# A change to a kernel

A Trainium2 kernel in raw Bass. Each change is traced through the code before it is run; then its result is given, and at the end why.

## The inputs

From the reference program:

~~~python
kernel_name = 'mk_gnn_preln_d4_gnn_r8_570dd1'
~~~

The reference program's inputs, by name, type and shape:

~~~text
x: float32 [6250, 64]
src: int32 [206250]
dst: int32 [206250]
edge_attr_32: float32 [206250, 32]
edge_attr_64: float32 [206250, 64]
L0_gnn_beta: float32 [1]
L1_gnn_eps: float32 [1]
L1_gnn_W1: float32 [64, 128]
L1_gnn_b1: float32 [128]
L1_gnn_gamma1: float32 [128]
L1_gnn_beta1: float32 [128]
L1_gnn_W2: float32 [128, 64]
L1_gnn_b2: float32 [64]
L1_gnn_gamma2: float32 [64]
L1_gnn_beta2: float32 [64]
L2_gnn_W_e: float32 [160, 64]
L2_gnn_b_e: float32 [64]
L2_gnn_W_v: float32 [128, 64]
L2_gnn_b_v: float32 [64]
~~~

## The kernel

This version passes the check below. Parts that the changes do not touch are left out, as marked.

~~~python
import numpy as np
import concourse.bass as bass
from concourse import mybir
from contextlib import ExitStack
F32 = mybir.dt.float32
I32 = mybir.dt.int32
I16 = mybir.dt.int16
F16 = mybir.dt.float16
ALU = mybir.AluOpType
ACT = mybir.ActivationFunctionType
AX = mybir.AxisListType
N, E, D = 6250, 206250, 64
D_EDGE = 32
P = 128
NT = -(-N // P)
NPAD = P * NT
NROWS = NPAD + P
G = 14
C = -(-E // (P * G))
PART = 8
NS = 4
GROUPS = C // NS
T = C * G
EC = G * P
W = 64
NO_NODE = 16384
MAX_PASSES = N // W + 1
BIG = 1.0e30
LN_EPS = BN_EPS = 1e-5
ROW0 = D + 2
ST0 = 2 * D + 3
S_DEN, S_MAX, S_EA, S_DEG = D, D + 1, D + 2, 2 * D + 2
NQ = -(-NPAD // 512)
PAIRS = T // 2
CP = G // 2
PW = 12
PH = PW // 2
CR = 4
CU = 4
CW = W + PW
NB = 224
# ... lines 42 to 48 stand in the diff
    with ctx:
        def sb(name, shape, dt=F32):
            return ctx.enter_context(nc.sbuf_tensor(name, shape, dt))
        def ps(name, shape):
            return ctx.enter_context(nc.psum_tensor(name, shape, F32))
        def sem(name):
            return ctx.enter_context(nc.semaphore(name))
        def dram(name, shape, dt=F32):
            return nc.dram_tensor(name, shape, dt, kind="Internal").ap()
        h0_rows = dram("h0_rows", (NPAD, ROW0))
        h_rows = [dram(f"h_rows{i}", (NPAD, D)) for i in range(3)]
        win_rows = [dram(f"win_rows{i}", (NROWS, D)) for i in range(2)]
        state0 = dram("state0", (NROWS, ST0))
        sums = [dram(f"sums{i}", (NROWS, D)) for i in range(3)]
        span_d = dram("span_d", (C, 2))
        rel_rows = dram("rel_rows", (C, EC), I16)
        pair_d = dram("pair_d", (2, PAIRS))
        edge_counts = dram("edge_counts", (P, NROWS * NT), F16)
        x = sb("x", [P, NT, D])
        h = sb("h", [P, NT, D])
        h_flat = h[:, :, :].rearrange("p t f -> p (t f)")
        tmp = sb("tmp", [P, NT, D])
        arena = sb("arena", [P, NT * ST0])
        state = arena[:, :].rearrange("p (t f) -> p t f", f=ST0)
        cat = arena[:, 0:NT * 2 * D].rearrange("p (t f) -> p t f", f=2 * D)
        y1t = arena[:, 0:NPAD]
        hT = sb("hT", [P, NPAD])
        ident = sb("ident", [P, P])
        halves = sb("halves", [P, D])
        dense = sb("dense", [1, 1], I32)
        tests = sb("tests", [1, 8])
        col = sb("col", [P, 8, NT])
        w1_sb = sb("w1_sb", [D, 2 * D])
        w2_sb = sb("w2_sb", [2 * D, D])
        wsd_sb = sb("wsd_sb", [D + 1, 2 * D])
        wv_sb = sb("wv_sb", [2 * D, D])
        bv_sb = sb("bv_sb", [P, D])
        par = sb("par", [P, 8])
        bn1 = sb("bn1", [P, NQ, 6])
        bna = sb("bna", [P, 8])
        src_sb = sb("src_sb", [P, T + (NS - 1) * G], I32)
        dcol = sb("dcol", [P, T])
        iota_row = sb("iota_row", [P, 2, W])
        iota_col = sb("iota_col", [P, 2])
        base0 = sb("base0", [1, C], I32)
        base = sb("base", [1, C], I32)
        spans = sb("spans", [P, C, 2])
        stat = sb("stat", [P, 8])
        stat2 = sb("stat2", [P, 2 * CP])
        passes = sb("passes", [1, 2], I32)
        idx = sb("idx", [P, NS, G], I32)
        g = sb("g", [P, NS, G, ROW0])
# ... lines 101 to 106 stand in the diff
        drow = sb("drow", [W, 2, EC], I16)
        ea = sb("ea", [P, 2, G, D + 1])
        win = sb("win", [W + D_EDGE, 2, D])
        sc = sb("sc", [P, 2, 4, G])
        st_in = sb("st_in", [W, ST0])
        st_out = sb("st_out", [W, ST0])
        mrg = sb("mrg", [W, 2, 8])
        rel16 = weighted[:, :, :].rearrange("p g w -> p (g w)").bitcast(I16)[:, 0:EC]
        key, key_next, src_row = hT[:, 0:T], hT[:, T:2 * T], hT[:, 2 * T:3 * T]
        pair_min, pair_max = h_flat[:, 0:PAIRS + 2], h_flat[0:1, PAIRS + 2:2 * PAIRS + 2]
        offset = h_flat[0:1, 2 * PAIRS + 2:3 * PAIRS + 2].bitcast(I32)
        quotient, dst, place = (edge_space[:, i * T:(i + 1) * T] for i in range(3))
        iota_wide, offset_f = edge_space[:, 3 * T:3 * T + PW * NT], edge_space[0:1, 3 * T + 600:3 * T + 600 + PAIRS]
        one16 = tmp[:, :, :].rearrange("p t f -> p (t f)").bitcast(F16)
# ... lines 121 to 131 stand in the diff
                  for space in (arena[:, 0:NB * NT // 2], edge_space[:, 0:NB * NT // 2])]
        ps_x = ps("ps_x", [P, 16, W])
        ps_t = ps("ps_t", [P, 16, P])
        ps_ab = ps("ps_ab", [P, 2, 512])
        ps_a, ps_b = ps_ab[:, 0, :], ps_ab[:, 1, :]
        turned = ps_t[:, :, :].rearrange("p a b -> p (a b)")[:, 0:G * W].rearrange("p (g w) -> p g w", w=W)
        pair_banks = [ps_t[:, 0:8, :].rearrange("p (b x) c -> p b (x c)", b=2),
                      ps_t[:, 8:16, :].rearrange("p (b x) c -> p b (x c)", b=2),
                      ps_x[:, :, :].rearrange("p (b x) c -> p b (x c)", b=2), ps_ab[:, :, :]]
        banks = [ps_t[:, 4 * i:4 * i + 4, :].rearrange("p a b -> p (a b)") for i in range(4)]
        def iota_rows():
            return iota_row[:, 1, :].rearrange("p (o w) -> p o w", o=1).to_broadcast([P, G, W])
        def per_edge(a):
            return a.rearrange("p (g o) -> p g o", o=1).to_broadcast([P, G, W])
        def per_node(a):
            return a.rearrange("p (t o) -> p t o", o=1).to_broadcast([P, NT, D])
        def node_rows(table, width):
            return table[0:NPAD, 0:width].rearrange("(p t) f -> p t f", t=NT)
        s_load = sem("s_load")
        s_vec = sem("s_vec")
        s_act = sem("s_act")
        s_pool = sem("s_pool")
        s_pe = sem("s_pe")
        s_store = sem("s_store")
        s_spans = sem("s_spans")
        s_pairs = sem("s_pairs")
        s_tail = sem("s_tail")
        c_made, c_counted, c_copied = sem("c_made"), sem("c_counted"), sem("c_copied")
        c_stored = sem("c_stored")
        d_loaded = [sem("d_loaded0"), sem("d_loaded1")]
        d_split, d_parts, d_product, d_copied = sem("d_split"), sem("d_parts"), sem("d_product"), sem("d_copied")
        d_rows, d_added = sem("d_rows"), sem("d_added")
        d_fetched, d_gathered = sem("d_fetched"), sem("d_gathered")
        counts = {}
        def bump(which, ins, by=1):
            ins.then_inc(which, by)
            counts[which.name] = counts.get(which.name, 0) + by
            return counts.get(which.name, 0)
        def at(which):
            return counts.get(which.name, 0)
        def link(eng, ins):
            eng.wait_ge(s_vec, bump(s_vec, ins))
        with nc.Block() as block:
            @block.sync
            def _(sp):
                def load(dst, src):
                    bump(s_load, sp.dma_start(dst, src), 16)
                load(x[:, :, :], x_in.rearrange("(p t) f -> p t f", t=NT))
                load(src_sb[:, 0:T], src_c)
                load(arena[:, 0:T].bitcast(I32), dst_c)
                load(hT[0:C, 0:EC].bitcast(I32), dst_r)
                with nc.allow_non_contiguous_dma("a value per partition"):
                    load(par[:, 0:1], b1.rearrange("(p o) -> p o", o=1))
                    load(par[:, 1:2], gamma1.rearrange("(p o) -> p o", o=1))
# ... lines 186 to 212 left out
            def _(dve):
                dve.memset(ea[:, :, :, D:D + 1], 1.0)
                dve.memset(wsd_sb[D:D + 1, 0:D], 0.0)
                dve.memset(src_sb[:, T:T + (NS - 1) * G], 0)
                link(dve, dve.memset(tmp[:, :, :], 0.0))
                dve.wait_ge(s_load, at(s_load))
        with nc.Block() as block:
            @block.vector
            def _(dve):
                dst, dstf, real = hT[0:C, 0:EC].bitcast(I32), hT[0:C, 2048:2048 + EC], hT[0:C, 4096:4096 + EC]
                link(dve, dve.tensor_copy(dstf, dst))
                link(dve, dve.tensor_reduce(stat[0:C, 0:1], dstf, AX.X, ALU.min))
                link(dve, dve.tensor_scalar(real, dstf, float(N), None, ALU.is_lt))
                link(dve, dve.tensor_tensor(real, dstf, real, ALU.mult))
                link(dve, dve.tensor_reduce(stat[0:C, 2:3], real, AX.X, ALU.max))
                link(dve, dve.tensor_tensor(stat[0:C, 1:2], stat[0:C, 2:3], stat[0:C, 0:1], ALU.subtract))
                counts["spans known"] = at(s_vec)
                link(dve, dve.tensor_scalar(rel16[0:C, :], dstf, stat[0:C, 0:1], None, ALU.subtract))
                counts["rows relative"] = at(s_vec)
                pairs = [v.rearrange("c (q e) -> c q e", q=CP) for v in (dstf, real)]
                link(dve, dve.tensor_reduce(stat2[0:C, 0:CP], pairs[0], AX.X, ALU.min))
                link(dve, dve.tensor_scalar(stat2[0:C, 0:CP], stat2[0:C, 0:CP], float(N), None, ALU.min))
                link(dve, dve.tensor_reduce(stat2[0:C, CP:2 * CP], pairs[1], AX.X, ALU.max))
# ... lines 236 to 243 left out
                link(dve, dve.tensor_copy(dcol[:, 0:T], arena[:, 0:T].bitcast(I32)))
                link(dve, dve.tensor_tensor(
                    dcol[:, 0:T].rearrange("p (c g) -> p c g", g=G),
                    dcol[:, 0:T].rearrange("p (c g) -> p c g", g=G),
                    spans[:, :, 0:1].to_broadcast([P, C, G]), ALU.subtract))
            @block.sync
            def _(sp):
                sp.wait_ge(s_vec, counts["spans known"])
                sp.dma_start(span_d, stat[0:C, 0:2]).then_inc(s_store, 16)
                sp.wait_ge(s_store, 16)
                sp.dma_start(spans[:, :, :], span_d.rearrange("(o c) f -> o c f", o=1)
                             .to_broadcast([P, C, 2])).then_inc(s_spans, 16)
                sp.wait_ge(s_vec, counts["rows relative"])
                sp.dma_start(rel_rows[0:C, :], rel16[0:C, :]).then_inc(s_store, 16)
                sp.wait_ge(s_vec, counts["pairs known"])
                for i in range(2):
                    sp.dma_start(pair_d[i:i + 1, :].rearrange("o (c q) -> (o c) q", q=CP),
                                 stat2[0:C, i * CP:(i + 1) * CP]).then_inc(s_store, 16)
                sp.wait_ge(s_store, 64)
                counts[s_store.name] = 64
                sp.dma_start(pair_min[:, 0:PAIRS], pair_d[0:1, :].to_broadcast([P, PAIRS])).then_inc(s_pairs, 16)
# ... lines 265 to 270 left out
        with nc.Block() as block:
# ... lines 272 to 278 left out
            def _(sp):
# ... lines 280 to 285 left out
                sp.dma_start(edge_counts[:, N * NT:NPAD * NT],
                             onehot[:, :, :, :].rearrange("p s g w -> p (s g w)").bitcast(F16)
# ... lines 288 to 294 left out
        def layernorm_relu():
            mean, var = col[:, 0, :], col[:, 1, :]
            squares = hT[:, 0:NT * D].rearrange("p (t f) -> p t f", f=D)
# ... lines 298 to 315 left out
        def transpose_nodes(rows, width, to):
            first, done = at(s_pe), at(s_vec)
            by_node = to.rearrange("f (p t) -> f t p", t=NT)
            starts = list(range(0, NT, 4))
            with nc.Block() as block:
                @block.tensor
                def _(pe):
                    for n, t0 in enumerate(starts):
                        if n >= 2:
                            pe.wait_ge(s_vec, done + n - 1)
                        for t in range(t0, min(t0 + 4, NT)):
                            last = pe.transpose(banks[n % 2][0:width, (t - t0) * P:(t - t0 + 1) * P],
                                                rows[:, t, :], ident[:, :])
                        bump(s_pe, last)
# ... lines 330 to 338 left out
        def project(weights, rows_in, to, bias, gamma, shift, width, stats):
            pe0, act0 = at(s_pe), at(s_act)
            mv, scale = bna[0:width, 0:2], bna[0:width, 2:3]
            with nc.Block() as block:
# ... lines 343 to 351 left out
                def _(act):
                    for q in range(NQ):
                        n = min(512, NPAD - 512 * q)
                        act.wait_ge(s_pe, pe0 + q + 1)
                        bump(s_act, act.activation(to[:, 512 * q:512 * q + n], banks[q % 2][0:width, 0:n],
                                                   ACT.Identity, bias=bias))
                @block.vector
                def _(dve):
                    for q in range(NQ):
                        n = min(512, N - 512 * q)
                        dve.wait_ge(s_act, act0 + q + 1)
                        link(dve, dve.bn_stats(stats[0:width, q, :], to[:, 512 * q:512 * q + n]))
# ... lines 364 to 366 left out
            with nc.Block() as block:
# ... lines 368 to 376 left out
                def _(act):
                    bump(s_act, act.activation(scale, scale, ACT.Sqrt))
                    act.wait_ge(s_vec, counts["affine"])
                    bump(s_act, act.activation(to, to, ACT.Relu, scale=scale, bias=bna[0:width, 4:5]))
# ... lines 381 to 394 left out
        e = {name: sem("e_" + name) for name in (
# ... lines 396 to 398 left out
            "state", "new_top", "pair", "scales", "scaled", "merged", "stored")}
# ... lines 400 to 403 left out
        def start_counts(eng, *names):
            for name in names:
                eng.sem_inc(e[name], START[name])
# ... lines 407 to 420 left out
        def over_windows(one_pass):
            start_windows()
            n = nc.values_load(passes[0:1, 1:2], min_val=1, max_val=MAX_PASSES)
# ... lines 424 to 431 left out
        def gather_chunks(pool, table, width):
            with pool.Fori(0, GROUPS) as i:
                for j in range(NS):
# ... lines 435 to 437 left out
                    pool.sem_inc(e["gathering"], 1)
                    for t in range(G):
                        pool.indirect_dma_start(
                            g[:, j, t, 0:width], None, table,
                            bass.IndirectOffsetOnAxis(ap=idx[:, j, t:t + 1], axis=0)
# ... lines 443 to 445 left out
        def take_sources(dve, k, j):
            dve.wait_ge(e["summed"], done("summed", k - NS))
            dve.tensor_copy(idx[:, j, :], src_sb[:, bass.ds(k * G, G)]).then_inc(e["idx"], 1)
        def window_of(eng, k):
            return eng.value_load(base[0:1, bass.ds(k, 1)], min_val=0, max_val=N)
        def attention_pass():
            def loads(i, j):
                return i * (NS * 8) + j // 2 * 16 + 16
            def over_chunks(eng, step):
                with eng.Fori(0, GROUPS - 1) as i:
                    for j in range(NS):
                        step(i, j, True)
                for j in range(NS):
                    step(GROUPS - 1, j, j < NS - 1)
            with nc.Block() as block:
# ... lines 461 to 464 left out
                def _(sp):
                    def load_destinations(k, s):
                        sp.wait_ge(e["hot"], done("hot", k - 2))
                        sp.sem_inc(e["loading"], 1)
                        sp.dma_start(drow[:, s, :], rel_rows[bass.ds(k, 1), :]
                                     .to_broadcast([W, EC])).then_inc(e[f"rel{s}"], 16)
                    def load_window(k, s):
                        window = window_of(sp, k)
                        sp.wait_ge(e["dst"], done("dst", k - 2))
                        sp.sem_inc(e["loading"], 1)
                        sp.dma_start(win[0:W, s, :], win_rows[0][bass.ds(window, W), :]
                                     ).then_inc(e[f"win{s}"], 16)
                    def load_attributes(k, s):
                        sp.wait_ge(e["attr_summed"], done("attr_summed", k - 2))
                        sp.sem_inc(e["loading"], 1)
                        sp.dma_start(ea[:, s, :, 0:D], ea64_c[bass.ds(k, 1), :, :, :]
                                     .rearrange("o p g f -> (o p) g f")).then_inc(e[f"attr{s}"], 16)
                    def step(i, j, more):
                        k, s = i * NS + j, j % 2
                        rows = state0[bass.ds(window_of(sp, k), W), :]
# ... lines 485 to 491 left out
                        sp.sem_inc(e["loading"], 1)
                        sp.dma_start(rows, st_out[:, :]).then_inc(e["stored"], 16)
                        sp.wait_ge(e["stored"], k * 16 + 16)
                        sp.sem_inc(e["loading"], 1)
# ... lines 496 to 501 left out
                    over_chunks(sp, step)
                @block.tensor
                def _(pe):
                    start_counts(pe, "dst", "summed", "attr_summed", "turned")
                    def spread_rows(i, j):
# ... lines 507 to 510 left out
                        for t in range(G):
                            last = pe.matmul(ps_x[:, t, :], lhs[0:W, s, t * P:(t + 1) * P],
                                             win[0:W, s, :], start=True, stop=True)
                        last.then_inc(e["dst"], 1)
                    def spread_scores(i, j):
# ... lines 516 to 518 left out
                        pe.sem_inc(e["spreading"], 1)
                        for t in range(G):
                            last = pe.transpose(ps_t[0:W, t, :], sc[:, s, 0, t:t + 1].to_broadcast([P, W]),
                                                ident[:, :])
                            if t + 1 in (PART, G):
                                last.then_inc(e["spread"], 1)
                    def step(i, j, more):
                        k, s = i * NS + j, j % 2
                        for t in range(G):
                            if t in (0, PART):
                                pe.wait_ge(e["p"], k * 2 + (1 if t == 0 else 2))
                                pe.sem_inc(e["turning"], 1)
                            last = pe.transpose(turned[:, t, :], off_window[:, s, t * P:(t + 1) * P],
                                                ident[0:W, 0:W])
                        last.then_inc(e["turned"], 1)
# ... lines 534 to 537 left out
                        for t in range(G):
                            last = pe.matmul(ps_a[0:W, 0:D + 1], weighted[:, t, :], g[:, j, t, 0:D + 1],
                                             start=(t == 0), stop=(t == G - 1))
                        last.then_inc(e["summed"], 1)
# ... lines 542 to 545 left out
                        for t in range(G):
                            last = pe.matmul(ps_b[0:W, 0:D + 1], onehot[:, s, t, :], ea[:, s, t, :],
                                             start=(t == 0), stop=(t == G - 1))
                        last.then_inc(e["attr_summed"], 1)
                    spread_rows(0, 0)
                    spread_scores(0, 0)
                    over_chunks(pe, step)
                @block.vector
                def _(dve):
                    start_counts(dve, "hot", "merged", "score", "product")
                    def one_hots(i, j):
# ... lines 557 to 559 left out
                        dve.tensor_scalar(lhs[0:W, s, :], drow[:, s, :], iota_col[0:W, 1:2], None,
                                          ALU.is_equal)
# ... lines 562 to 576 left out
                    def maxima(i, j):
                        k, s = i * NS + j, j % 2
                        for n, (t0, t1) in enumerate(((0, PART), (PART, G))):
                            part = off_window[:, s, t0 * P:t1 * P].rearrange("w (g p) -> w g p", p=P)
# ... lines 581 to 583 left out
                            dve.sem_inc(e["reducing"], 1)
                            dve.tensor_tensor_reduce(
                                out=part, in0=ps_t[0:W, t0:t1, :], in1=part, scale=1.0,
# ... lines 587 to 592 left out
                    def step(i, j, more):
# ... lines 594 to 596 left out
                        dve.tensor_tensor(onehot[:, s, :, :], per_edge(dcol[:, bass.ds(k * G, G)]),
                                          iota_rows(), ALU.is_equal).then_inc(e["columns"], 1)
# ... lines 599 to 608 left out
                        dve.tensor_tensor(mrg[:, s, 3:4], mrg[:, s, 0:1], mrg[:, s, 1:2],
                                          ALU.subtract).then_inc(e["pair"], 1)
# ... lines 611 to 629 left out
                    over_chunks(dve, step)
                @block.scalar
                def _(act):
                    start_counts(act, "weighted")
                    with act.Fori(0, GROUPS) as i:
                        for j in range(NS):
                            k, s = i * NS + j, j % 2
                            act.wait_ge(e["minus_top"], k + 1)
                            for t0, t1 in ((0, PART), (PART, G)):
                                part = off_window[:, s, t0 * P:t1 * P]
                                act.activation(part, part, ACT.Exp, bias=mrg[:, s, 6:7]).then_inc(e["p"], 1)
# ... lines 641 to 643 left out
                            act.wait_ge(e["pair"], k + 1)
                            act.activation(mrg[:, s, 4:6], mrg[:, s, 2:4], ACT.Exp).then_inc(e["scales"], 1)
        def is_dense(eng):
            return eng.value_load(dense[0:1, 0:1], min_val=0, max_val=1)
        def sum_pass(table, total):
            with nc.Block() as block:
# ... lines 650 to 654 left out
                def _(pe):
                    with pe.If(is_dense(pe) == 0):
                        start_counts(pe, "summed")
                        with pe.Fori(0, GROUPS) as i:
                            for j in range(NS):
# ... lines 660 to 663 left out
                                for t in range(G):
                                    last = pe.matmul(ps_a[0:W, 0:D], onehot[:, j % 2, t, :], g[:, j, t, 0:D],
                                                     start=(t == 0), stop=(t == G - 1))
                                last.then_inc(e["summed"], 1)
                @block.vector
                def _(dve):
                    with dve.If(is_dense(dve) == 0):
# ... lines 671 to 673 left out
                        with dve.Fori(0, GROUPS) as i:
                            for j in range(NS):
# ... lines 676 to 678 left out
                                dve.tensor_tensor(onehot[:, j % 2, :, :], per_edge(dcol[:, bass.ds(k * G, G)]),
                                                  iota_rows(), ALU.is_equal).then_inc(e["hot"], 1)
# ... lines 681 to 690 left out
        def add_window(act, total, k):
            rows = total[bass.ds(window_of(act, k), W), :]
# ... lines 693 to 696 left out
        def message_pass():
            with nc.Block() as block:
# ... lines 699 to 702 left out
                def _(sp):
                    with sp.Fori(0, GROUPS) as i:
                        for j in range(NS):
# ... lines 706 to 708 left out
                            sp.sem_inc(e["loading"], 1)
                            sp.dma_start(drow[:, j % 2, :], rel_rows[bass.ds(k, 1), :]
                                         .to_broadcast([W, EC])).then_inc(e[f"rel{j % 2}"], 16)
                            sp.wait_ge(e["dst"], done("dst", k - 2))
                            sp.sem_inc(e["loading"], 1)
                            sp.dma_start(lhs[W:W + D_EDGE, j % 2, :], ea32_t[:, bass.ds(k * EC, EC)]
                                         ).then_inc(e[f"attr{j % 2}"], 16)
                            sp.dma_start(win[0:W, j % 2, :], win_rows[1][bass.ds(window, W), :]
                                         ).then_inc(e[f"win{j % 2}"], 16)
                @block.tensor
                def _(pe):
                    start_counts(pe, "dst", "summed")
                    with pe.Fori(0, GROUPS) as i:
                        for j in range(NS):
                            k = i * NS + j
                            pe.wait_ge(e["hot"], done("hot", k))
                            pe.wait_ge(e[f"attr{j % 2}"], i * (NS * 8) + j // 2 * 16 + 16)
                            pe.wait_ge(e[f"win{j % 2}"], i * (NS * 8) + j // 2 * 16 + 16)
                            pe.wait_ge(e["score"], done("score", k - 1))
                            for t in range(G):
                                last = pe.matmul(ps_x[:, t, :], lhs[:, j % 2, t * P:(t + 1) * P],
                                                 win[:, j % 2, :], start=True, stop=True)
                            last.then_inc(e["dst"], 1)
                            pe.wait_ge(e["p"], k + 1)
                            pe.wait_ge(e["merged"], done("merged", k - 1))
                            for t in range(G):
                                last = pe.matmul(ps_a[0:W, 0:D], onehot[:, j % 2, t, :], weighted[:, t, :],
                                                 start=(t == 0), stop=(t == G - 1))
                            last.then_inc(e["summed"], 1)
                @block.vector
                def _(dve):
                    start_counts(dve, "hot", "merged", "score")
                    for k in range(NS - 1):
                        take_sources(dve, k, k)
                    with dve.Fori(0, GROUPS) as i:
                        for j in range(NS):
                            k = i * NS + j
                            take_sources(dve, k + (NS - 1), (j + NS - 1) % NS)
                            dve.wait_ge(e["summed"], done("summed", k - 1))
                            dve.tensor_tensor(onehot[:, j % 2, :, :], per_edge(dcol[:, bass.ds(k * G, G)]),
                                              iota_rows(), ALU.is_equal)
                            dve.wait_ge(e[f"rel{j % 2}"], i * (NS * 8) + j // 2 * 16 + 16)
                            dve.tensor_scalar(lhs[0:W, j % 2, :], drow[:, j % 2, :], iota_col[0:W, 1:2], None,
                                              ALU.is_equal).then_inc(e["hot"], 1)
                            dve.wait_ge(e[f"rows{j}"], i * (16 * G) + 16 * G)
                            dve.wait_ge(e["dst"], done("dst", k))
                            dve.tensor_tensor(weighted[:, :, :], g[:, j, :, 0:D], ps_x[:, 0:G, :],
                                              ALU.add).then_inc(e["score"], 1)
                            dve.wait_ge(e["state"], k * 16 + 16)
                            dve.wait_ge(e["summed"], done("summed", k))
                            dve.tensor_tensor(st_out[:, 0:D], st_in[:, 0:D], ps_a[0:W, 0:D],
                                              ALU.add).then_inc(e["merged"], 1)
                @block.scalar
                def _(act):
                    with act.Fori(0, GROUPS) as i:
                        for j in range(NS):
                            k = i * NS + j
                            rows = sums[1][bass.ds(window_of(act, k), W), :]
                            act.dma_start(st_in[:, 0:D], rows).then_inc(e["state"], 16)
                            act.wait_ge(e["score"], done("score", k))
                            act.activation(weighted[:, :, :], weighted[:, :, :], ACT.Relu
                                           ).then_inc(e["p"], 1)
# ... lines 771 to 776 stand in the diff
                pool.iota(iota_wide, pattern=[[1, PW * NT]], base=0, channel_multiplier=0,
                          allow_small_or_imprecise_dtypes=True).then_inc(s_pool, 1)
            @block.vector
            def _(dve):
                first, second, third = pair_min[:, 0:PAIRS], pair_min[:, 1:PAIRS + 1], pair_min[:, 2:PAIRS + 2]
                link(dve, dve.memset(pair_min[:, PAIRS:PAIRS + 2], float(N)))
                def test(place, left, right, most):
                    n = left.shape[-1]
                    link(dve, dve.tensor_tensor(offset_f[:, 0:n], left, right, ALU.subtract))
                    link(dve, dve.tensor_reduce(tests[:, place:place + 1], offset_f[:, 0:n], AX.X, ALU.max))
                    link(dve, dve.tensor_scalar(tests[:, place:place + 1], tests[:, place:place + 1],
                                                float(most), None, ALU.subtract))
                test(0, second[0:1, :], first[0:1, :], PW)
                test(1, pair_max, first[0:1, :], PW - 1)
                test(2, pair_max, second[0:1, :], 0)
                test(3, pair_max, third[0:1, :], -1)
                chunk_ends = pair_min[0:1, CP:PAIRS + 1:CP]
                test(4, chunk_ends, pair_min[0:1, 0:PAIRS:CP], W)
                link(dve, dve.tensor_copy(tests[:, 5:6], first[0:1, 0:1]))
                link(dve, dve.tensor_reduce(tests[:, 6:7], tests[:, 0:6], AX.X, ALU.max))
                link(dve, dve.tensor_scalar(tests[:, 6:7], tests[:, 6:7], 0.0, None, ALU.is_le))
                link(dve, dve.tensor_copy(dense[:, :], tests[:, 6:7]))
                link(dve, dve.tensor_tensor(
                    offset_f.rearrange("o (c q) -> o c q", q=CP),
                    first[0:1, :].rearrange("o (c q) -> o c q", q=CP),
                    spans[0:1, :, 0:1].to_broadcast([1, C, CP]), ALU.subtract))
                link(dve, dve.tensor_scalar(offset_f, offset_f, 0.0, float(W), ALU.max, ALU.min))
                link(dve, dve.tensor_copy(offset, offset_f))
                whole = quotient.bitcast(I32)
                link(dve, dve.tensor_copy(key, src_sb[:, 0:T]))
                link(dve, dve.tensor_scalar(src_row, key, 1.0 / NT, None, ALU.mult))
                link(dve, dve.tensor_copy(whole, src_row))
                link(dve, dve.tensor_copy(src_row, whole))
                link(dve, dve.scalar_tensor_tensor(key, src_row, -float(NT), key, ALU.mult, ALU.add))
                for wrong, step in ((ALU.is_lt, -1.0), (ALU.is_ge, 1.0)):
                    link(dve, dve.tensor_scalar(key_next, key, 0.0 if step < 0 else float(NT), step,
                                                wrong, ALU.mult))
                    link(dve, dve.tensor_tensor(src_row, src_row, key_next, ALU.add))
                    link(dve, dve.scalar_tensor_tensor(key, key_next, -float(NT), key, ALU.mult, ALU.add))
                link(dve, dve.tensor_tensor(
                    dst.rearrange("p (c g) -> p c g", g=G), dcol[:, :].rearrange("p (c g) -> p c g", g=G),
                    spans[:, :, 0:1].to_broadcast([P, C, G]), ALU.add))
                for to, mins in ((key_next, second), (key, first)):
                    link(dve, dve.tensor_tensor(
                        place.rearrange("p (q s) -> p q s", s=2), dst.rearrange("p (q s) -> p q s", s=2),
                        mins.rearrange("p (q o) -> p q o", o=1).to_broadcast([P, PAIRS, 2]), ALU.subtract))
                    link(dve, dve.scalar_tensor_tensor(to, place, float(NT), key, ALU.mult, ALU.add))
                link(dve, dve.tensor_copy(src_row16[:, 0:T], src_row))
                link(dve, dve.tensor_scalar(key_next16[:, 0:T], key_next, 2000.0, -2000.0, ALU.min, ALU.max))
                dve.wait_ge(s_pool, 5)
                link(dve, dve.tensor_copy(iota16, iota_wide))
                link(dve, dve.scalar_tensor_tensor(halves[:, :], ident[:, D:2 * D], 1.0 / SPLIT, ident[:, 0:D],
                                                   ALU.mult, ALU.add))
# ... lines 830 to 841 stand in the diff
                def tile_hots(to, keys, first):
                    n = to.shape[1]
                    dve.tensor_tensor(to, iota_tiles[:, first:first + n, :],
                                      keys.rearrange("p (o g) -> p o g", o=1).to_broadcast([P, n, G]),
                                      ALU.is_equal)
                def source_hots(v, start, first):
# ... lines 848 to 905 stand in the diff
            def _(sp):
                with sp.Fori(0, C // CU) as i:
# ... lines 908 to 918 stand in the diff
                def _(sp):
                    with sp.If(is_dense(sp) == 1):
                        for s in range(2):
                            sp.dma_start(blocks[s].rearrange("p w a -> p (w a)"),
                                         edge_counts[:, s * NB * NT:(s + 1) * NB * NT]
                                         ).then_inc(d_loaded[s], 16)
        def sum_neighbours(table, total):
            blocks_done, rows_done, added_done = at(d_product), at(d_rows), at(d_added)
            copied0, parts0, split0 = at(d_copied), at(d_parts), at(d_split)
            loads0, fetched0 = at(d_loaded[0]), at(d_fetched)
            n_blocks = NPAD // NB
            sums_rows = arena[:, 0:NT * D].rearrange("p (t f) -> p t f", f=D)
            low = hT[:, 0:NT * D].rearrange("p (t f) -> p t f", f=D)
            by_node = hT[:, :].rearrange("f (p t) -> f t p", t=NT)
            starts = list(range(0, NT, 8))
            with nc.Block() as block:
                @block.sync
                def _(sp):
                    with sp.If(is_dense(sp) == 1):
                        with sp.Fori(0, n_blocks // 2 - 1) as i:
                            for s in range(2):
                                sp.wait_ge(d_product, i * 2 + (blocks_done + s + 1))
                                sp.sem_inc(d_fetched, 1)
                                sp.dma_start(blocks[s].rearrange("p w a -> p (w a)"),
                                             edge_counts[:, bass.ds(i * (2 * NB * NT) + (s + 2) * NB * NT,
                                                                    NB * NT)]
                                             ).then_inc(d_loaded[s], 16)
                @block.vector
                def _(dve):
                    with dve.If(is_dense(dve) == 1):
                        dve.tensor_copy(parts[:, :, 0:D], h[:, :, :]).then_inc(d_split, 1)
                        dve.wait_ge(d_split, split0 + 1)
                        dve.tensor_tensor(low, h[:, :, :], parts[:, :, 0:D], ALU.subtract).then_inc(d_split, 1)
                        dve.wait_ge(d_split, split0 + 2)
                        dve.tensor_scalar(parts[:, :, D:2 * D], low, SPLIT, None, ALU.mult).then_inc(d_split, 1)
                        dve.wait_ge(d_split, split0 + 3)
                        dve.sem_inc(d_parts, 1)
                        with dve.Fori(0, n_blocks // 2) as i:
                            for s in range(2):
                                dve.wait_ge(d_product, i * 2 + (blocks_done + s + 1))
                                dve.tensor_copy(hT[:, bass.ds(i * (2 * NB) + s * NB, NB)],
                                                banks[s][:, 0:NB]).then_inc(d_copied, 1)
                @block.tensor
                def _(pe):
                    with pe.If(is_dense(pe) == 1):
                        pe.wait_ge(d_parts, parts0 + 1)
                        with pe.Fori(0, n_blocks // 2) as i:
                            for s in range(2):
                                pe.wait_ge(d_loaded[s], i * 16 + (loads0 + 16))
                                pe.wait_ge(d_copied, i * 2 + (copied0 + s + 1))
                                for a in range(NT):
                                    last = pe.matmul(banks[s][:, 0:NB], parts[:, a, :], blocks[s][:, :, a],
                                                     start=(a == 0), stop=(a == NT - 1))
                                last.then_inc(d_product, 1)
                @block.scalar
                def _(act):
                    with act.If(is_dense(act) == 1):
                        act.sem_inc(d_copied, 2)
# ... lines 977 to 979 left out
            with nc.Block() as block:
                @block.tensor
                def _(pe):
                    with pe.If(is_dense(pe) == 1):
                        for n, t0 in enumerate(starts):
                            if n >= 2:
                                pe.wait_ge(d_added, added_done + n - 1)
                            for t in range(t0, min(t0 + 8, NT)):
                                last = pe.matmul(banks[n % 2][:, (t - t0) * D:(t - t0 + 1) * D],
                                                 by_node[:, t, :], halves[:, :], start=True, stop=True)
                            last.then_inc(d_rows, 1)
# ... lines 991 to 1055 left out
        transpose_nodes(tmp, D, hT[0:D, :])
        project(w1_sb[:, :], hT[0:D, :], y1t, par[:, 0:1], par[:, 1:2], par[:, 2:3], P, bn1)
        project(w2_sb[:, :], y1t, hT[0:D, :], par[0:D, 3:4], par[0:D, 4:5], par[0:D, 5:6], D, bn1)
        with nc.Block() as block:
            pe0, vec0 = at(s_pe), at(s_vec)
            by_node = hT[0:D, :].rearrange("f (p t) -> f t p", t=NT)
            starts = list(range(0, NT, 8))
            @block.tensor
            def _(pe):
                for n, t0 in enumerate(starts):
                    if n >= 2:
                        pe.wait_ge(s_vec, vec0 + n - 1)
                    for t in range(t0, min(t0 + 8, NT)):
                        last = pe.transpose(banks[n % 2][:, (t - t0) * D:(t - t0 + 1) * D], by_node[:, t, :],
                                            ident[0:D, 0:D])
                    bump(s_pe, last)
# ... lines 1072 to 1081 left out
        transpose_nodes(h, D, hT[0:D, :])
        with nc.Block() as block:
            pe0, vec0 = at(s_pe), at(s_vec)
            hT_nodes = hT[0:D + 1, :].rearrange("f (p t) -> f t p", t=NT)
            pq = arena[:, 0:NT * 2 * D].rearrange("p (t f) -> p t f", f=2 * D)
            starts = list(range(0, NT, 4))
            @block.tensor
            def _(pe):
                pe.wait_ge(s_vec, vec0 + 1)
                for n, t0 in enumerate(starts):
                    if n >= 2:
                        pe.wait_ge(s_vec, vec0 + n)
                    for t in range(t0, min(t0 + 4, NT)):
                        last = pe.matmul(banks[n % 2][:, (t - t0) * P:(t - t0 + 1) * P], hT_nodes[:, t, :],
                                         wsd_sb[:, :], start=True, stop=True)
                    bump(s_pe, last)
            @block.vector
            def _(dve):
                bump(s_vec, dve.memset(hT[D:D + 1, :], 1.0))
# ... lines 1101 to 1114 left out
        transpose_nodes(cat, 2 * D, hT[:, :])
        with nc.Block() as block:
            pe0, vec0 = at(s_pe), at(s_vec)
            cat_nodes = hT[:, :].rearrange("f (p t) -> f t p", t=NT)
            starts = list(range(0, NT, 8))
            @block.tensor
            def _(pe):
                for n, t0 in enumerate(starts):
                    if n >= 2:
                        pe.wait_ge(s_vec, vec0 + n - 1)
                    for t in range(t0, min(t0 + 8, NT)):
                        last = pe.matmul(banks[n % 2][:, (t - t0) * D:(t - t0 + 1) * D], cat_nodes[:, t, :],
                                         wv_sb[:, :], start=True, stop=True)
                    bump(s_pe, last)
# ... lines 1129 to 1162 left out
def lay_out(inputs):
    a = {k: np.ascontiguousarray(v) for k, v in inputs.items()}
    pad = T * P - E
# ... lines 1166 to 1168 left out
    arrays = {
        "x_in": np.concatenate([a["x"], np.zeros((NPAD - N, D), np.float32)]),
        "src_c": edges(a["src"].astype(np.int32)).reshape(T, P).T,
        "dst_c": dst.reshape(T, P).T,
        "dst_r": dst.reshape(C, EC),
        "ea32_t": edges(a["edge_attr_32"]).T,
        "ea64_c": edges(a["edge_attr_64"]).reshape(C, G, P, D).transpose(0, 2, 1, 3),
# ... lines 1176 to 1181 left out
~~~

## The check

Each version is built for the chip and then run in the instruction-level simulator with its race detector on. The run must end, and the outputs must be finite and agree with the reference within bounds. A version can fail by a data race, a semaphore race, a deadlock, NaN or inf, wrong values, a read of memory that it has not written, or a refusal by the build. The simulator fills memory that was never written with NaN and refuses most reads of bytes that still belong to an earlier tile.

## Change 1, to the kernel above

~~~diff
--- before.py
+++ after.py
@@ -42,7 +42,7 @@
 SPLIT = 2.0 ** 11
 assert C % NS == 0 and NS % 2 == 0 and N + W <= NROWS and G % 2 == 0 and NPAD % (2 * NB) == 0
 assert PART < G
-assert C % CU == 0 and CU * CP % CR == 0 and CU % 2 == 0 and CR + 3 <= CP
+assert C % CU == 0 and CU * CP % CR == 0 and CU % 2 == 0
 def gnn_layers(nc, x_in, src_c, dst_c, dst_r, ea32_t, ea64_c, beta, eps, w1, b1, gamma1, beta1,
                w2, b2, gamma2, beta2, w_e, b_e, w_v, b_v, out):
     ctx = ExitStack()
@@ -101,6 +101,7 @@
         onehot = sb("onehot", [P, 2, G, W])
         weighted = sb("weighted", [P, G, W])
         product = sb("product", [P, G, W])
+        hot_src = sb("hot_src", [P, CU, P, G], F16)
         edge_space = sb("edge_space", [P, 4 * EC])
         lhs = edge_space[0:W + D_EDGE, 0:2 * EC].rearrange("w (s e) -> w s e", s=2)
         off_window = edge_space[0:W, 2 * EC:4 * EC].rearrange("w (s e) -> w s e", s=2)
@@ -121,11 +122,13 @@
         iota16 = one16[:, 0:PW * NT]
         hot_dst = one16[:, 600:600 + 2 * CR * PW * NT].rearrange("p (s n) -> p s n", s=2 * CR)
         iota_tiles = edge_space[:, 0:P * G // 2].bitcast(F16).rearrange("p (n g) -> p n g", g=G)
-        hot_next = edge_space[:, T:T + NT * G].bitcast(F16).rearrange("p (s n g) -> p s n g", s=2, g=G)
-        hot_src = arena[:, 3840:3840 + P * G].bitcast(F16).rearrange("p (s n g) -> p s n g", s=2, g=G)
-        src_row16 = hT[:, 3 * T:3 * T + PAIRS + CP].bitcast(F16)
-        key_next16 = edge_space[:, 6300:6300 + PAIRS + CP].bitcast(F16)
-        chunk_counts = [arena[:, i * 1920:i * 1920 + CW * NT // 2].bitcast(F16) for i in range(2)]
+        hot_next = edge_space[:, 3000:3000 + CU * NT * G // 2].bitcast(F16) \
+            .rearrange("p (s n g) -> p s n g", s=CU, g=G)
+        src_row16 = hT[:, 3 * T:3 * T + PAIRS + 2 * CP].bitcast(F16)
+        key_next16 = edge_space[:, 6300:6300 + PAIRS + 2 * CP].bitcast(F16)
+        chunk_counts = [space.bitcast(F16) for space in
+                        [arena[:, i * 1920:i * 1920 + CW * NT // 2] for i in range(CU - 1)]
+                        + [edge_space[:, 1000:1000 + CW * NT // 2]]]
         parts = g[:, :, :, :].rearrange("p s g f -> p (s g f)").bitcast(F16)[:, 0:NT * 2 * D] \
             .rearrange("p (t f) -> p t f", f=2 * D)
         blocks = [space.bitcast(F16).rearrange("p (w a) -> p w a", a=NT)
@@ -771,6 +774,10 @@
                             act.wait_ge(e["merged"], done("merged", k))
                             act.dma_start(rows, st_out[:, 0:D]).then_inc(e["stored"], 16)
                             act.wait_ge(e["stored"], k * 16 + 16)
+        def chunk_of(u):
+            return u // (2 * CP) * 2 + u % 2
+        def pair_of(u):
+            return u % (2 * CP) // 2
         with nc.Block() as block:
             @block.gpsimd
             def _(pool):
@@ -830,12 +837,13 @@
         with nc.Block() as block:
             @block.vector
             def _(dve):
-                link(dve, dve.memset(arena[:, 0:3840 + 2 * CP * P], 0.0))
-                link(dve, dve.memset(edge_space[:, T:T + NT * G], 0.0))
+                link(dve, dve.memset(arena[:, 0:1920 * (CU - 1)], 0.0))
+                link(dve, dve.memset(edge_space[:, 1000:6000], 0.0))
                 link(dve, dve.tensor_copy(iota_tiles, iota16[:, 0:P].rearrange("p (n o) -> p n o", o=1)
                                           .to_broadcast([P, P, G])))
-                link(dve, dve.memset(src_row16[:, T:T + G], -1.0))
-                link(dve, dve.memset(key_next16[:, T:T + G], -1.0))
+                link(dve, dve.memset(hot_src[:, CU - 1, :, :], 0.0))
+                link(dve, dve.memset(src_row16[:, T:T + 2 * G], -1.0))
+                link(dve, dve.memset(key_next16[:, T:T + 2 * G], -1.0))
         with nc.Block() as block:
             @block.vector
             def _(dve):
@@ -848,58 +856,59 @@
                     tile_hots(hot_src[:, v, first:first + P // 2, :], src_row16[:, bass.ds(start, G)], first)
                 def next_hots(v, start):
                     tile_hots(hot_next[:, v, :, :], key_next16[:, bass.ds(start, G)], 0)
-                source_hots(0, 0, 0)
-                source_hots(0, 0, P // 2)
-                next_hots(0, 0)
+                for v in range(2):
+                    source_hots(v, v * G, 0)
+                    source_hots(v, v * G, P // 2)
+                    next_hots(v, v * G)
                 with dve.Fori(0, C // CU) as i:
                     for u in range(CU * CP):
-                        q = i * (CU * CP) + u
-                        dve.wait_ge(c_counted, q + 1)
-                        v, start = (u // CP + 1) % 2, (i * CU + u // CP + 1) * G
-                        if u % CP == CR:
-                            source_hots(v, start, 0)
-                        elif u % CP == CR + 1:
-                            source_hots(v, start, P // 2)
-                        elif u % CP == CR + 2:
-                            next_hots(v, start)
+                        dve.wait_ge(c_counted, i * (CU * CP) + (u + 1))
+                        if u % 2 == 1 and u % (2 * CP) < 12:
+                            ahead = u // (2 * CP) * 2 + 2 + u % (2 * CP) // 6
+                            start = (i * CU + ahead) * G
+                            if u % 6 < 4:
+                                source_hots(ahead % CU, start, u % 6 // 2 * (P // 2))
+                            else:
+                                next_hots(ahead % CU, start)
+                        tile = i * (CU * G) + (chunk_of(u) * G + pair_of(u) * 2)
                         for s in range(2):
                             last = dve.tensor_scalar(hot_dst[:, 2 * (u % CR) + s, :], iota16,
-                                                     key[:, bass.ds(q * 2 + s, 1)], None, ALU.is_equal)
+                                                     key[:, bass.ds(tile + s, 1)], None, ALU.is_equal)
                         last.then_inc(c_made, 1)
             @block.tensor
             def _(pe):
                 pe.sem_inc(c_counted, CR)
                 with pe.Fori(0, C // CU) as i:
                     for u in range(CU * CP):
-                        q = i * (CU * CP) + u
+                        r, c, pair = i * (CU * CP) + u, chunk_of(u), pair_of(u)
                         to = pair_banks[u % CR]
-                        pe.wait_ge(c_made, q + 1)
-                        pe.wait_ge(c_copied, q + 1)
+                        pe.wait_ge(c_made, r + 1)
+                        pe.wait_ge(c_copied, r + 1)
                         for s in range(2):
                             for b in range(2):
-                                last = pe.matmul(to[:, b, 0:PH * NT], hot_src[:, u // CP % 2, :, 2 * (u % CP) + s],
+                                last = pe.matmul(to[:, b, 0:PH * NT], hot_src[:, c, :, 2 * pair + s],
                                                  hot_dst[:, 2 * (u % CR) + s, b * PH * NT:(b + 1) * PH * NT],
                                                  start=(s == 0), stop=(s == 1))
                             if s == 0:
-                                v = (u - 1) % (CU * CP)
-                                for t in (2 * (v % CP), 2 * (v % CP) + 1):
-                                    pe.matmul(to[:, 0, 0:NT], hot_src[:, v // CP % 2, :, t],
-                                              hot_next[:, v // CP % 2, :, t], start=False, stop=False)
+                                before = (c * CP + pair - 1) % (CU * CP)
+                                for t in range(2 * (before % CP), 2 * (before % CP) + 2):
+                                    pe.matmul(to[:, 0, 0:NT], hot_src[:, before // CP, :, t],
+                                              hot_next[:, before // CP, :, t], start=False, stop=False)
                         last.then_inc(c_counted, 1)
             @block.scalar
             def _(act):
                 act.sem_inc(c_copied, CR)
-                act.sem_inc(c_stored, 32)
+                act.sem_inc(c_stored, 16 * CU)
                 with act.Fori(0, C // CU) as i:
                     for u in range(CU * CP):
-                        q = i * (CU * CP) + u
-                        if u % CP == 0:
-                            act.wait_ge(c_stored, (i * CU + u // CP) * 16 + 16)
-                        start = act.value_load(offset[0:1, bass.ds(q, 1)], min_val=0, max_val=W)
-                        act.wait_ge(c_copied, q + CR)
-                        act.wait_ge(c_counted, q + (CR + 1))
+                        r, c, pair = i * (CU * CP) + u, chunk_of(u), pair_of(u)
+                        if pair == 0:
+                            act.wait_ge(c_stored, i * (CU * 16) + (c * 16 + 16))
+                        start = act.value_load(offset[0:1, bass.ds(i * (CU * CP) + (c * CP + pair), 1)], min_val=0, max_val=W)
+                        act.wait_ge(c_copied, r + (CR - 1))
+                        act.wait_ge(c_counted, r + (CR + 1))
                         act.activation(
-                            chunk_counts[u // CP % 2][:, bass.ds(start * NT, PW * NT)]
+                            chunk_counts[c][:, bass.ds(start * NT, PW * NT)]
                             .rearrange("p (b n) -> p b n", b=2),
                             pair_banks[u % CR][:, :, 0:PH * NT], ACT.Copy).then_inc(c_copied, 1)
             @block.sync
@@ -908,11 +917,12 @@
                     for u in range(CU):
                         c = i * CU + u
                         window = sp.value_load(base0[0:1, bass.ds(c, 1)], min_val=0, max_val=N)
-                        sp.wait_ge(c_copied, c * CP + (CP + CR))
-                        sp.wait_ge(c_stored, c * 16 + 32)
+                        last = u // 2 * (2 * CP) + 2 * CP - 2 + u % 2
+                        sp.wait_ge(c_copied, i * (CU * CP) + (last + 1 + CR))
+                        sp.wait_ge(c_stored, c * 16 + 16 * CU)
                         sp.dma_start(edge_counts[:, bass.ds(window * NT, W * NT)],
-                                     chunk_counts[u % 2][:, 0:W * NT]).then_inc(c_stored, 16)
-                sp.wait_ge(c_stored, C * 16 + 32)
+                                     chunk_counts[u][:, 0:W * NT]).then_inc(c_stored, 16)
+                sp.wait_ge(c_stored, C * 16 + 16 * CU)
         def load_first_counts():
             with nc.Block() as block:
                 @block.sync
~~~

### Trace

**1. Hunks in order.**
- The assert loses `CR + 3 <= CP`.
- `hot_src` becomes its own buffer `[P, CU, P, G]` F16.
- `hot_next` gets CU slots at edge_space word 3000. `src_row16` and `key_next16` get 2·CP words of tail. `chunk_counts` becomes four buffers, three in arena and one at edge_space word 1000.
- `chunk_of` and `pair_of` are new: two chunks are interleaved.
- The memsets change region.
- The Vector loop builds the hots ahead on odd `u`, over four slots, gated by `c_counted`.
- The Tensor loop takes `c`, `pair` and `before` from the new order.
- The Scalar loop waits `c_copied` at `r + (CR - 1)` and `c_stored` with CU credits.
- The sync loop uses a new `last` and CU credits.

**2. Constants and space.** NT = 49, NPAD = 6272, C = 116, T = 1624, PAIRS = 812, CP = 7, CR = CU = 4, so one trip has 28 units and there are 29 trips. The added buffer costs 4·128·14·2 = 14336 bytes per partition. Adding up the visible buffers (x, h and tmp 37632, arena 25676, hT 25088, edge_space 28672, g 14784 and the rest) gives about 197400 bytes. Usable space is about 208 KiB = 212992. The sum leaves roughly 15 KiB.

**3. Do the aliased regions collide?** In edge_space:
- `iota_tiles` 0..896
- `chunk_counts[3]` 1000..2862
- `hot_next` 3000..4372
- `key_next16` 6300..7126, of 7168

These are disjoint. The memset of 1000..6000 covers `iota_wide` (4872..5460), but `iota16` was already copied into tmp, and `offset` lives in h. In arena, three buffers of 1862 words at stride 1920 end at 5702, of 6419. `src_row16` is hT 4872..5698, after `src_row` ends at 4872. No overlap.

**4. Reads before writes.** Unit 0 of trip 0 has before = 27, that is slot 3, pair 6. `memset(hot_src[:, CU - 1, :, :], 0.0)` and the 1000..6000 memset write both operands first. Slots 0 and 1 are made before the loop, slots 2 and 3 inside it. The last trip (i = 28) reaches chunk 117: start = 1638, ending at 1652 = T + 2·G, which the two -1.0 memsets fill. Closed by those lines.

**5. Is every slot fully built?** At u = 1, 3, 5: ahead = 2, and u % 6 = 1, 3, 5 gives first half, second half, next. At u = 7, 9, 11: ahead = 3, same order. At u = 15, 17, 19: ahead = 4, with u % 6 = 3, 5, 1 giving second half, next, first half. At u = 21, 23, 25: ahead = 5, likewise. All three parts are built every time, in a rotated order in the second half of the trip. Slot 2 is complete at u = 5 and used from u = 14. Slot 0 is complete at 19 and next used at u = 0 of the following trip. The producer side holds, because `c_made` rises on a later instruction of the in-order Vector queue.

**6. Is a slot free when it is rebuilt?** The Tensor engine gives CR = 4 credits at the start, then adds one per finished unit with `last.then_inc(c_counted, 1)`. The Vector engine at step u waits `c_counted >= i * 28 + u + 1`. So finished units number at least i·28 + u − 3, which proves only units up to u − 4 finished.

Trip 0, u = 15: the wait is for 16, so 12 units are finished, namely 0 to 11. `ahead = 14 // 14`-type arithmetic: 15 // 14 · 2 + 2 + (1 // 6) = 4, so slot 4 % 4 = 0. u % 6 = 3 selects `source_hots(0, 56, 64)`, which overwrites `hot_src[:, 0, 64:128, :]`, all 14 columns.

Which units read slot 0? chunk_of(12) = 0 and pair_of(12) = 6, so unit 12 reads `hot_src[:, 0, :, 12]` and column 13 as main operands, and columns 10 and 11 through `before`. Unit 12 is not among 0..11. The bytes overlap in rows 64..127.

**7. Does another wait order unit 12 before that write?** The printed Vector loop has only the `c_counted` wait. The tensor engine's unit 12 waits `c_made >= 13`, met once the Vector engine has issued and finished step 12, so it orders unit 12 after step 12, not before step 15. Its `c_copied >= 13` depends on unit 8's copy and can be late. With unit 12 held by that wait or still in flight, the Vector engine passes steps 13 and 14 (waits of 14 and 15: units up to 10) and step 15 on unit 11's completion. The engines are independent and meet only through semaphores, as the Trainium skill's architecture overview states. Nothing orders the two accesses.

**8. The same check at the other rebuilds.** u = 1 of trip 1 rebuilds slot 2: the wait is for 30, so 26 units are finished, 0 to 25. Unit 26 has chunk 2, pair 6, and also reads slot 2. This is a second instance. u = 7 rebuilds slot 3: units through 3 of that trip are finished, and the last reader is unit 0 through `before`. u = 21 rebuilds slot 1: units through 17 are finished, and the last reader is unit 14 through `before`. Those two hold. `hot_next` is safe too, at steps 5, 11, 17 and 23: at u = 17, units through 13 are finished. The dropped assert `CR + 3 <= CP` had made the three build steps fit in a chunk for the old placement, where the rebuild began at `u % CP == CR`.

**9. Remaining hand-offs.** The `hot_dst` slot u % 4 was read by unit u − 4, just covered by the same wait. The Scalar wait `c_copied >= r + 3` means copies through r − 2 are finished; r − 2 is the previous one into the same chunk buffer, and r − 1 goes to another buffer. `c_stored` for pair 0 asks for i·64 + c·16 + 16 against 64 credits, so the store four chunks back has landed. The sync engine's `last` for u = 0 is 12, and it waits for 17 = 13 copies + 4. For u = 3 it is 27, with a wait for 32. Stores are serialised by `c * 16 + 64`, so each wait on `c_stored` counts one definite set of increments. No cycle appears among these.

**10. The accumulation.** Both halves b open with start at s = 0 in their own banks, then `before` adds into bank 0, and s = 1 closes. Tile index i·56 + c·14 + 2·pair matches the original edge order. Arithmetic is sound if the reads see the intended data.

**11. Forecast.** The one fault found is the reuse of `hot_src` slots 0 and 2 one unit too early: step 15 against unit 12 in every trip, and step 1 against the previous trip's unit 26 in every trip after the first. The accesses are unordered by any printed wait, so a race detector should report it before any value is compared. Wrong values are possible behind it, but rank lower.

Verdict before the run: it fails with a data race (chance of passing: 5 in 100).

### Result

The version failed with a data race.

~~~text
RaceCondition: Single-core race (core 0)
WRITE(hot_src) without proper synchronization with prior op READ(hot_src) which is PE instruction #74, but this WRITE is only synchronized with PE instructions through #72.
Prior Instruction I-1051 :  PE Matmult out=[dt.float32@ps_t_set+512:[[2048, 128], [1, 294]]] in=[dt.float16@tmp_set+894:[[6272, 128], [1, 294]], dt.float16@hot_src_set+12:[[7168, 128], [14, 128]]] start_tensor_calc=True stop_tensor_calc=False tile_size=(128, 128) tile_position=(0, 0) 
Current Instruction I-658 : DVE TensorTensor out=[dt.float16@hot_src_set+896:[[7168, 128], [1, 896]]] in=[dt.float16@edge_space_set+896:[[14336, 128], [1, 896]], dt.float16@hT_set:R[DVE_tmp_667][[12544, 128], [0, 64], [1, 14]]] op=AluOpType.is_equal 
~~~

## Trying a fix

Step 6 found this fault. The READ of hot_src_set+12 with tmp_set+894 is unit 12's matmul for s = 0, b = 1; the WRITE at hot_src_set+896 is step 15's second half of slot 0. Step 8's case at u = 1 needs the same wait, one unit further.

~~~diff
--- before.py
+++ after.py
@@ -863,5 +863,5 @@
                 with dve.Fori(0, C // CU) as i:
                     for u in range(CU * CP):
-                        dve.wait_ge(c_counted, i * (CU * CP) + (u + 1))
+                        dve.wait_ge(c_counted, i * (CU * CP) + (u + (2 if u % (2 * CP) == 1 else 1)))
                         if u % 2 == 1 and u % (2 * CP) < 12:
                             ahead = u // (2 * CP) * 2 + 2 + u % (2 * CP) // 6
~~~

Step 15 now waits for 17, hence units through 12; step 1 of a later trip gets the previous trip's unit 26. Those are the last readers. Neither wait can close a cycle: both units need only hot_dst pairs already made. In trip 0, step 1 asks for 3 against four credits. Space and totals stay unchanged. The remaining risk is a hidden fault, perhaps in the looser Scalar wait on c_copied. Chance of passing: 87 in 100.

The patched version passed the check.

The run confirms that the longer wait at `u % (2 * CP) == 1` clears the reported race; no chip ran it. It cures both overlaps and gives up one unit of overlap at step 15 of every trip and at step 1 of every trip after trip 0, where the four credits already meet the longer wait. The looser Scalar wait also passed. The forecast's "need only hot_dst pairs already made" is too narrow: Tensor also waits on `c_copied`, though that chain requires no later Vector step.

## Why change 1 failed

The rule comes from the code: after `pe.sem_inc(c_counted, CR)`, a Vector wait proves only its count less four credits. Before the change, rebuilding began at `u % CP == CR`, when the next chunk's first unit, the last reader through its "before" operand, had just been proven finished.

A chip could be harmed too: the Trainium skill's architecture overview calls unsynced concurrent access to the same memory a real hazard.

The trace in hindsight. The forecast was right and so was its cause. Step 6 decided it, and step 7 found no other ordering wait. The result confirms that pair. Step 8's second instance is not named by the message; the arithmetic supports it, and the patched version lengthens the wait there as well, though no run tested that instance alone. Step 2's space sum is consistent with the build accepting the kernel.

To carry over. When a change reorders work over rotating buffers, subtract the initial semaphore credits from each wait and compare the last proven reader with the true last reader of the slot being rebuilt, at every rebuild step.
